# A change to a kernel

A Trainium2 kernel in raw Bass. Each change is traced through the code before it is run; then its result is given, and at the end why.

## The inputs

The reference program's inputs, by name, type and shape:

~~~text
x: float32 [32, 64, 128]
ctx_1024: float32 [32, 64, 128]
mask_SxS2_ik0: int32 [64, 64]
mask_Bx1x1xS2_if1: int32 [32, 1, 1, 64]
L0_xattn_sa_wq: float32 [128, 128]
L0_xattn_sa_bq: float32 [128]
L0_xattn_sa_wk: float32 [128, 128]
L0_xattn_sa_bk: float32 [128]
L0_xattn_sa_wv: float32 [128, 128]
L0_xattn_sa_bv: float32 [128]
L0_xattn_sa_wo: float32 [128, 128]
L0_xattn_sa_bo: float32 [128]
L0_xattn_ca_wq: float32 [128, 128]
L0_xattn_ca_bq: float32 [128]
L0_xattn_ca_wk: float32 [128, 128]
L0_xattn_ca_bk: float32 [128]
L0_xattn_ca_wv: float32 [128, 128]
L0_xattn_ca_bv: float32 [128]
L0_xattn_ca_wo: float32 [128, 128]
L0_xattn_ca_bo: float32 [128]
L0_xattn_ff_w1: float32 [128, 512]
L0_xattn_ff_b1: float32 [512]
L0_xattn_ff_w2: float32 [512, 128]
L0_xattn_ff_b2: float32 [128]
L0_xattn_g1: float32 [128]
L0_xattn_b1: float32 [128]
L0_xattn_g2: float32 [128]
L0_xattn_b2: float32 [128]
L0_xattn_g3: float32 [128]
L0_xattn_b3: float32 [128]
L0_ffn_Wr: float32 [128, 8]
L0_ffn_router_bias: float32 [8]
L0_ffn_Wg: float32 [4, 128, 64]
L0_ffn_Wu: float32 [4, 128, 64]
L0_ffn_Wd: float32 [4, 64, 128]
L0_ffn_conv_w: float32 [4, 1, 128]
L0_ffn_conv_b: float32 [128]
~~~

## The kernel

This version passes the check below. Parts that the changes do not touch are left out, as marked.

~~~python
from contextlib import ExitStack
import concourse.bass as bass
from concourse import mybir
F32 = mybir.dt.float32
BF16 = mybir.dt.bfloat16
I32 = mybir.dt.int32
U32 = mybir.dt.uint32
ALU = mybir.AluOpType
ACT = mybir.ActivationFunctionType
AX_X = mybir.AxisListType.X
P = 128
SEQ = 64
HEADS, DK = 16, 8
PAIRS = 2
TOK = PAIRS * P
BATCH = TOK // SEQ
ROWS = 4
HR = HEADS // ROWS
FF = 4
EXP, INNER = 4, 64
NE = 8
TAPS = 4
VW = DK + 1
NEG = -float(2 ** 100)
EPS = 1e-5
COLS = ["sa_bq", "sa_bk", "sa_bv", "ca_bq", "ca_bk", "ca_bv", "g1", "b1", "g2", "b2",
        "ff0", "ff1", "ff2", "ff3", "tap0", "tap1", "tap2", "tap3"]
ROWV = ["sa_bo", "g1", "b1", "ca_bo", "g2", "b2", "ff_b2", "g3", "b3", "conv_b"]
C_ID, C_HEAD, C_IOTA, C_PAIR, C_POW = 0, P, P + HR, P + HR + NE, P + HR + NE + P
C_END = C_POW + 2 * PAIRS
def program(nc, x, ctx, mask_self, mask_cross, wq_s, wk_s, wv_s, wo_s, wq_c, wk_c, wv_c, wo_c,
            w1, w2, wr, wg, wu, wd, cols_d, rows_d, rb_d, const_d, out):
    GROUPS = x.shape[0] * SEQ // TOK
    SCALE = float(DK) ** -0.5
    def by_group(a):
        return a.rearrange("b s d -> (b s) d").rearrange("(g p t) d -> g t p d", p=PAIRS, t=P)
    x_g, ctx_g, out_g = by_group(x), by_group(ctx), by_group(out)
    with ExitStack() as stack:
        def sb(name, shape, dt=F32):
            return stack.enter_context(nc.sbuf_tensor(name, shape, dt))
        def sem(name):
            return stack.enter_context(nc.semaphore(name))
        bank = [stack.enter_context(nc.psum_tensor(f"bank{i}", [P, 512], F32)) for i in range(8)]
        S_BANK, PT_BANK = bank[0:2], bank[2:4]
        O_BANK, PROJ, POST, FFB = bank[4:8]
        POST2 = POST[:, TOK:2 * TOK]
# ... lines 47 to 50 left out
        w1_sb = sb("w1_sb", [P, FF * P])
# ... lines 52 to 68 left out
        res2_b = sb("res2_b", [P, P])
# ... lines 70 to 72 left out
        def col(name):
            return cols[:, COLS.index(name):COLS.index(name) + 1]
        def row(name):
            return rows[:, ROWV.index(name), :]
        def pairs(r, n=PAIRS):
            return r.rearrange("p (a m) -> p a m", a=1).broadcast_to([P, n, r.shape[1]])
# ... lines 79 to 82 left out
        src_fm = {"S": sb("xnT", [P, TOK]), "C": sb("x1T", [P, TOK])}
        encT = sb("encT", [P, TOK])
        kv_fm = {"S": src_fm["S"], "C": encT}
        x2T = sb("x2T", [P, TOK])
# ... lines 87 to 96 left out
        LN = ("pre", "S", "C", "3", "4")
        y = {n: sb(f"y_{n}", [P, PAIRS, P]) for n in ("S", "C", "3")}
        z = {n: sb(f"z_{n}", [P, PAIRS, P]) for n in ("S", "C", "3", "4")}
        res = {n: sb(f"res_{n}", [P, PAIRS, P]) for n in ("S", "C", "3")}
# ... lines 101 to 105 left out
        hT = sb("hT", [P, FF, TOK])
        xb3 = sb("xb3", [P, PAIRS, P])
        xnew = sb("xnew", [P, PAIRS, P])
# ... lines 109 to 141 left out
        qk_done, v_done, q_ready = (both(n) for n in ("qk", "v", "q"))
        kT_ready, kbd_ready, vbd_ready = (both(n) for n in ("kT", "kbd", "vbd"))
        osum_step, o_ready, oT_done, oT_ready = (both(n) for n in ("osum", "o", "oTps", "oT"))
        y_done = {n: sem(f"yps_{n}") for n in ("S", "C", "3")}
        y_ready = {n: sem(f"y_{n}r") for n in ("S", "C", "3")}
        res_step = {n: sem(f"res_step_{n}") for n in ("S", "C", "3")}
        res_ready = {n: sem(f"res_{n}r") for n in ("S", "C", "3")}
# ... lines 149 to 154 left out
        zT_done = {n: sem(f"zTps_{n}") for n in LN}
        zT_ready = {n: sem(f"zT_{n}r") for n in LN}
        encT_done, encT_ready = sem("encTps"), sem("encT_ready")
        h_done = [sem("h_ps0"), sem("h_ps1")]
        h_ready = [sem("h_ready0"), sem("h_ready1")]
        xb3_ready, xz_step, xnew_ready, xnc_ready = (sem(n) for n in ("xb3", "xz_step", "xnew_r", "xnc_r"))
        logits_done, er_ready, route_step, cw_ready = (sem(n) for n in ("logits", "er", "route_step", "cw"))
# ... lines 162 to 165 left out
        hid_ready = [sem("hid0"), sem("hid1")]
        hidc_ready = [sem("hidc0"), sem("hidc1")]
        hidT_done, hidT_ready, acc_done = sem("hidTps"), sem("hidT_ready"), sem("acc")
        pass_ready, relu_ready, rest_ready, out_ready = (sem(n) for n in ("pass_ready", "relu", "rest", "out_sem"))
        def live(g):
            return not isinstance(g, int) or 0 <= g < GROUPS
        def follows(g):
            return not isinstance(g, int) or g >= 1
# ... lines 174 to 177 left out
        def two_back(ph, g, r):
            if r >= 2:
                return ph, ROWS * g + r - 1
            other, og = ("C", g - 2) if ph == "S" else ("S", g + 1)
            if not live(og):
                other, og = ph, g - 1
            return (other, ROWS * og + r + 3) if live(og) else None
        def parity(r):
            return r % 2
        PROJ_USES = [(q_ready["C"], -1), (hidT_ready, -4), (hid_ready[1], -3), (q_ready["S"], 1)]
        POST_USES = [(zT_ready["S"], -1), (encT_ready, -1), (oT_ready["C"], -2), (vbd_ready["C"], -1),
                     (y_ready["C"], -2), (zT_ready["pre"], 1), (zT_ready["4"], -3), (zT_ready["C"], -2),
                     (oT_ready["S"], 0), (vbd_ready["S"], 1), (y_ready["S"], 0)]
        FFB_USES = [(y_ready["3"], -3), (out_ready, -4), (er_ready, -3), (hid_ready[0], -3), (h_ready[0], -2),
                    (h_ready[1], -2)]
        def last_read(uses, n, t):
            for back in range(1, len(uses) + 1):
                m = n - back
                s, off = uses[m % len(uses)]
                g = t + off - (1 if m < 0 else 0)
                if live(g):
                    return s, g + 1
            return None
        def settle(eng):
            eng.wait_ge(first_loaded, 32)
        block = stack.enter_context(nc.Block())
        def run(eng, iteration):
            first, last = 4, GROUPS - 2
            for t in range(-1, first):
                iteration(t)
            with eng.Fori(first, last) as t:
                iteration(t)
            for t in range(last, GROUPS + 4):
                iteration(t)
        @block.sync
        def _(sp):
            def load_x(g):
                if follows(g):
                    sp.wait_ge(z_ready["pre"], g)
                sp.dma_start(x_tm[:], x_g[g]).then_inc(x_loaded, 16)
            def load_ctx(g):
                if follows(g):
                    sp.wait_ge(encT_done, g)
                sp.dma_start(ctx_tm[:], ctx_g[g]).then_inc(ctx_loaded, 16)
            def load_xres(g):
                if follows(g):
                    sp.wait_ge(xb3_ready, g)
                sp.dma_start(xres[:], x_g[g]).then_inc(xres_loaded, 16)
            load_x(0)
            sp.dma_start(cols[:], cols_d).then_inc(first_loaded, 16)
            sp.dma_start(w["S"]["k"][:], wk_s).then_inc(proj_loaded["S"], 16)
            sp.dma_start(msk_c[:], mask_cross.rearrange("(t b) i j k -> b t (i j k)", b=2)).then_inc(mask_loaded, 16)
            load_x(1)
            sp.dma_start(rows[:].rearrange("p a m -> p (a m)"),
                         rows_d.broadcast_to([P, len(ROWV) * P])).then_inc(rows_loaded, 16)
            sp.dma_start(rb[:], rb_d.broadcast_to([P, NE])).then_inc(rows_loaded, 16)
            for dst, a in ((w["S"]["o"], wo_s), (w["C"]["q"], wq_c), (w["C"]["k"], wk_c), (w["C"]["v"], wv_c),
                           (w["C"]["o"], wo_c)):
                sp.dma_start(dst[:], a).then_inc(proj_loaded["C"], 16)
            sp.dma_start(w1_sb[:], w1).then_inc(ffn_loaded, 16)
            sp.dma_start(w2_sb[:], w2.rearrange("(c p) n -> p c n", p=P)).then_inc(ffn_loaded, 16)
            sp.dma_start(wr_sb[:], wr).then_inc(mix_loaded, 16)
            sp.dma_start(wgu_sb[:, 0], wg.rearrange("e h i -> h e i")).then_inc(mix_loaded, 16)
            sp.dma_start(wgu_sb[:, 1], wu.rearrange("e h i -> h e i")).then_inc(mix_loaded, 16)
            sp.dma_start(wd_sb[:], wd.rearrange("(c e) i h -> (e i) c h", c=2)).then_inc(mix_loaded, 16)
            def iteration(t):
                if live(t):
                    load_ctx(t)
                if live(t - 2):
                    load_xres(t - 2)
                if live(t - 4):
                    sp.wait_ge(out_ready, t - 3)
                    sp.dma_start(out_g[t - 4], y_out[:]).then_inc(stored, 16)
                if live(t + 2) and not (isinstance(t, int) and t < 0):
                    load_x(t + 2)
            run(sp, iteration)
            sp.wait_ge(stored, 16 * GROUPS)
        @block.gpsimd
        def _(pool):
            def clear(ph, zeros, step):
                for buf in zeros:
                    last = nc.gpsimd.memset(buf[:], 0.0)
                last.then_inc(setup_step, 1)
                pool.wait_ge(setup_step, step)
                nc.gpsimd.memset(vbd[ph][0:SEQ, :, :, 0, DK:VW], 1.0)
                nc.gpsimd.memset(vbd[ph][SEQ:P, :, :, 1, DK:VW], 1.0).then_inc(pool_setup, 1)
            def late_setup():
                clear("C", (qz["C"], vbd["C"], z4T), 2)
                pool.wait_ge(pool_setup, 2)
                pool.wait_ge(rows_loaded, 32)
                nc.gpsimd.tensor_tensor(res1_b[:], row("b1"), row("ca_bo"), ALU.add)
                nc.gpsimd.tensor_tensor(res2_b[:], row("b2"), row("ff_b2"), ALU.add).then_inc(setup_step, 1)
                pool.wait_ge(setup_step, 3)
            clear("S", (qz["S"], vbd["S"]), 1)
            pool.wait_ge(pool_setup, 1)
            pool.wait_ge(first_loaded, 32)
            def residual_self(g):
                pool.wait_ge(z_ready["pre"], g + 1)
                if follows(g):
                    pool.wait_ge(y_ready["S"], g)
                nc.gpsimd.tensor_tensor(res["S"][:], xn[:], pairs(row("sa_bo")), ALU.add).then_inc(res_ready["S"], 1)
            def residual(n, frm, gain, bias, g):
                pool.wait_ge(z_ready[frm], g + 1)
                if follows(g):
                    pool.wait_ge(y_ready[n], g)
                nc.gpsimd.tensor_tensor(res[n][:], z[frm][:], pairs(gain), ALU.mult).then_inc(res_step[n], 1)
                pool.wait_ge(res_step[n], g + 1)
                nc.gpsimd.tensor_tensor(res[n][:], res[n][:], pairs(bias), ALU.add).then_inc(res_ready[n], 1)
            def roots(n, g):
                if n in ("pre", "4"):
                    pool.wait_ge(var_ready[n], g + 1)
                    src, power = var[n][:], const[:, C_POW + PAIRS:C_END]
                else:
                    pool.wait_ge(mean_done[n], g + 1)
                    src, power = mv[n][:, :, 1], const[:, C_POW:C_POW + PAIRS]
                if follows(g):
                    pool.wait_ge(z_ready[n], g)
                nc.gpsimd.tensor_tensor(root[n][:], src, power, ALU.pow).then_inc(root_ready[n], 1)
            def layer_output(g):
                pool.wait_ge(xres_loaded, 16 * (g + 1))
                if follows(g):
                    pool.wait_ge(xnew_ready, g)
                nc.gpsimd.tensor_tensor(xb3[:], xres[:], pairs(row("b3")), ALU.add).then_inc(xb3_ready, 1)
                pool.wait_ge(z_ready["3"], g + 1)
                if follows(g):
                    pool.wait_ge(z_ready["4"], g)
                nc.gpsimd.tensor_tensor(xnew[:], z["3"][:], pairs(row("g3")), ALU.mult).then_inc(xz_step, 1)
                pool.wait_ge(xz_step, g + 1)
                pool.wait_ge(xb3_ready, g + 1)
                nc.gpsimd.tensor_tensor(xnew[:], xnew[:], xb3[:], ALU.add).then_inc(xnew_ready, 1)
            def conv_bias(g):
                pool.wait_ge(xnew_ready, g + 1)
                if follows(g):
                    pool.wait_ge(pass_ready, g)
                nc.gpsimd.tensor_tensor(xnc[:], xnew[:], pairs(row("conv_b")), ALU.add).then_inc(xnc_ready, 1)
            def weigh_hidden(g):
                pool.wait_ge(cw_ready, g + 1)
                for p in range(PAIRS):
                    pool.wait_ge(hid_ready[p], g + 1)
                    if follows(g):
                        pool.wait_ge(hidT_done, g)
                    nc.gpsimd.tensor_tensor(
                        hidc[:, p].rearrange("p (e i) -> p e i", e=EXP), hid[:, p].rearrange("p (e i) -> p e i", e=EXP),
                        cwh[:, p].rearrange("p (e i) -> p e i", i=1).broadcast_to([P, EXP, INNER]),
                        ALU.mult).then_inc(hidc_ready[p], 1)
            def add_passes(g):
                pool.wait_ge(pass_ready, g + 1)
                pool.wait_ge(relu_ready, g + 1)
                if follows(g):
                    pool.wait_ge(out_ready, g)
                nc.gpsimd.tensor_tensor(rest[:], pass_x[:], pass_r[:], ALU.add).then_inc(rest_ready, 1)
            def iteration(t):
                if live(t):
                    residual_self(t)
                if live(t - 4):
                    weigh_hidden(t - 4)
                if live(t - 3):
                    roots("3", t - 3)
                    layer_output(t - 3)
                if live(t - 4):
                    add_passes(t - 4)
                if live(t + 1):
                    roots("pre", t + 1)
                if live(t - 3):
                    roots("4", t - 3)
                if live(t - 2):
                    roots("C", t - 2)
                if live(t - 1):
                    residual("C", "S", row("g1"), res1_b[:], t - 1)
                if live(t - 3):
                    conv_bias(t - 3)
                if live(t - 2):
                    residual("3", "C", row("g2"), res2_b[:], t - 2)
                if live(t):
                    roots("S", t)
                if isinstance(t, int) and t == -1:
                    late_setup()
            run(pool, iteration)
        @block.vector
        def _(dve):
            def chain(s, g, n, done=0):
                at = [done]
                def link(ins):
                    at[0] += 1
                    assert at[0] <= n
                    ins.then_inc(s, 1)
                    dve.wait_ge(s, g * n + at[0])
                return link
# ... lines 366 to 368 left out
            def late_setup():
                for b in range(2):
                    nc.vector.tensor_copy(pick_s[:, b * SEQ:(b + 1) * SEQ], const[0:SEQ, 0:SEQ])
                nc.vector.tensor_copy(pick_c[:], const[0:2, C_PAIR:C_PAIR + P])
                for k in range(TAPS):
                    nc.vector.tensor_scalar(diag[:, k, :], ident, col(f"tap{k}"), None, ALU.mult)
                dve.wait_ge(mask_loaded, 32)
                nc.vector.tensor_scalar(neg_s[:], msk_s[:], 0.0, NEG, ALU.is_equal, ALU.mult)
                nc.vector.tensor_scalar(neg_c[:], msk_c[:], 0.0, NEG, ALU.is_equal, ALU.mult).then_inc(dve_setup, 1)
                dve.wait_ge(rows_loaded, 32)
# ... lines 379 to 393 left out
            def moments(n, src, g):
                for p in range(PAIRS):
                    last = nc.vector.bn_stats(stats[n][:, p, :], src[:, p, :])
                unit = 16 if n == "pre" else 1
                last.then_inc(stats_done[n], unit)
                settle(dve)
                dve.wait_ge(stats_done[n], unit * (g + 1))
                for p in range(PAIRS):
                    last = nc.vector.bn_aggr(mv[n][:, p, :], stats[n][:, p, :])
                last.then_inc(mean_done[n], 1)
                if n in ("pre", "4"):
                    dve.wait_ge(mean_done[n], g + 1)
                    nc.vector.tensor_scalar(var[n][:], mv[n][:, :, 1], EPS, None, ALU.add).then_inc(var_ready[n], 1)
            def normalise(n, src, dst, g, used, times=1):
                dve.wait_ge(root_ready[n], g + 1)
                scale = root[n]
                if n not in ("pre", "4"):
                    link = chain(inv_step[n], g, 2)
                    link(nc.vector.tensor_scalar(inv[n][:], root[n][:], EPS, None, ALU.add))
                    link(nc.vector.reciprocal(inv[n][:], inv[n][:]))
                    scale = inv[n]
                for s in used:
                    if follows(g):
                        dve.wait_ge(s, g)
                for p in range(PAIRS):
                    last = nc.vector.tensor_scalar(dst[:, p, :], src[:, p, :], mv[n][:, p, 0:1], scale[:, p:p + 1],
                                                   ALU.subtract, ALU.mult)
                last.then_inc(z_ready[n], 1)
            def post_moments(n, psum, g):
                dve.wait_ge(y_done[n], g + 1)
                dve.wait_ge(res_ready[n], g + 1)
                nc.vector.tensor_tensor(y[n][:].rearrange("p a m -> p (a m)"), psum[:, 0:TOK],
                                        res[n][:].rearrange("p a m -> p (a m)"), ALU.add).then_inc(y_ready[n], 1)
                dve.wait_ge(y_ready[n], g + 1)
                moments(n, y[n], g)
            def heads_out(ph, g):
                o = O_BANK[:, 0:2 * HEADS * VW].rearrange("p (h c) -> p h c", c=VW)
                dve.wait_ge(pv_done[ph], ROWS * (g + 1))
                nc.vector.reciprocal(rsum[ph][:], o[:, :, DK]).then_inc(osum_step[ph], 1)
                dve.wait_ge(osum_step[ph], g + 1)
                if follows(g):
                    dve.wait_ge(oT_done[ph], g)
                nc.vector.tensor_tensor(
                    o_tm[ph][:].rearrange("p a (h d) -> p (a h) d", d=DK), o[:, :, 0:DK],
                    rsum[ph][:].rearrange("p (h d) -> p h d", d=1).broadcast_to([P, 2 * HEADS, DK]),
                    ALU.mult).then_inc(o_ready[ph], 1)
# ... lines 440 to 446 left out
            def route_best(g):
                link = chain(route_step, g, 9)
                dve.wait_ge(er_ready, g + 1)
                if follows(g):
                    dve.wait_ge(pass_ready, g)
                link(nc.vector.tensor_scalar(score[:], e_r[:], 1.0, None, ALU.add))
                link(nc.vector.reciprocal(score[:], score[:]))
                nc.vector.tensor_tensor(biased[:], score[:], pairs(rb[:]), ALU.add).then_inc(biased_done, 1)
                settle(dve)
                dve.wait_ge(biased_done, g + 1)
                for p in range(PAIRS):
                    last = nc.vector.max(top[:, p, :], biased[:, p, :])
                last.then_inc(top_done, 1)
                settle(dve)
                dve.wait_ge(top_done, g + 1)
                for p in range(PAIRS):
                    last = nc.vector.max_index(topi[:, p, :], top[:, p, :], biased[:, p, :])
                last.then_inc(topi_done, 1)
# ... lines 465 to 483 left out
            def gates(g, psums):
                for p in (1, 0):
                    dve.wait_ge(th_ready[p], g + 1)
                    nc.vector.scalar_tensor_tensor(out=sig[:, p], in0=th[:, p], scalar=1.0, in1=psums[p][:, 0:TOK],
                                                   op0=ALU.add, op1=ALU.mult).then_inc(gate_step[p], 1)
                for p in (1, 0):
                    dve.wait_ge(gate_step[p], g + 1)
                    if follows(g):
                        dve.wait_ge(hidc_ready[p], g)
                    nc.vector.tensor_tensor(hid[:, p], psums[p][:, TOK:2 * TOK], sig[:, p],
                                            ALU.mult).then_inc(hid_ready[p], 1)
            def passes(g):
                dve.wait_ge(xnc_ready, g + 1)
                dve.wait_ge(cw_ready, g + 1)
                if follows(g):
                    dve.wait_ge(rest_ready, g)
                for p in range(PAIRS):
                    last = nc.vector.scalar_tensor_tensor(out=pass_x[:, p], in0=z["4"][:, p], scalar=c46[:, p:p + 1],
                                                          in1=xnc[:, p], op0=ALU.mult, op1=ALU.add)
                last.then_inc(pass_ready, 1)
            def finish(g):
                dve.wait_ge(acc_done, g + 1)
                dve.wait_ge(rest_ready, g + 1)
                if follows(g):
                    dve.wait_ge(stored, 16 * g)
                nc.vector.tensor_tensor(y_out[:].rearrange("p a m -> p (a m)"), FFB[:, 0:TOK],
                                        rest[:].rearrange("p a m -> p (a m)"), ALU.add).then_inc(out_ready, 1)
            def iteration(t):
                soften(t, 0)
                if live(t - 4):
                    route_weights(t - 4)
                if live(t - 3):
                    post_moments("3", FFB, t - 3)
                soften(t, 1)
                if live(t - 2):
                    heads_out("C", t - 2)
                if live(t - 3):
                    normalise("3", y["3"], z["3"], t - 3, (xnew_ready,))
                if live(t + 1):
                    dve.wait_ge(x_loaded, 16 * (t + 2))
                    moments("pre", x_tm, t + 1)
                soften(t, 2)
                if live(t - 1):
                    spread_keys("C", t - 1)
                if live(t - 3):
                    dve.wait_ge(xnew_ready, t - 2)
                    moments("4", xnew, t - 3)
                soften(t, 3)
                if live(t - 4):
                    passes(t - 4)
                if live(t + 1):
                    normalise("pre", x_tm, xn, t + 1, (zT_done["pre"], res_ready["S"]))
                if isinstance(t, int) and t == -1:
                    late_setup()
                if live(t - 3):
                    normalise("4", xnew, z["4"], t - 3, (zT_done["4"], pass_ready, relu_ready))
                if live(t - 2):
                    post_moments("C", POST, t - 2)
                soften(t, 4)
                if live(t - 2):
                    normalise("C", y["C"], z["C"], t - 2, (zT_done["C"], res_ready["3"]))
                if live(t - 4):
                    finish(t - 4)
                soften(t, 5)
                if live(t):
                    heads_out("S", t)
                if live(t - 3):
                    gates(t - 3, (FFB, PROJ))
                soften(t, 6)
                if live(t + 1):
                    spread_keys("S", t + 1)
                soften(t, 7)
                if live(t):
                    post_moments("S", POST, t)
                if live(t - 3):
                    route_best(t - 3)
                if live(t):
                    normalise("S", y["S"], z["S"], t, (zT_done["S"], res_ready["C"]))
            run(dve, iteration)
        @block.scalar
        def _(act):
            def load_weights():
                act.dma_start(const[:], const_d).then_inc(first_loaded, 16)
                act.dma_start(w["S"]["q"][:], wq_s).then_inc(proj_loaded["S"], 16)
                act.dma_start(w["S"]["v"][:], wv_s).then_inc(proj_loaded["S"], 16)
                act.dma_start(msk_s[:], mask_self).then_inc(mask_loaded, 16)
                nc.scalar.preload_act_table_set("exp_and_others")
            load_weights()
            def exponentials(t, c):
                ph, g, r = slot(t, c)
                if not live(g):
                    return
                b, back = parity(c), two_back(ph, g, r)
                act.wait_ge(shift_done[ph], ROWS * g + r + 1)
                nc.scalar.activation(prob[:, b, :], prob[:, b, :], ACT.Exp).then_inc(exp_done[ph], 1)
            def copy_probT(t, c):
                ph, g, r = slot(t, c)
                if not live(g):
                    return
                b, back = parity(c), two_back(ph, g, r)
                act.wait_ge(probT_done[ph], ROWS * g + r + 1)
                if back:
                    act.wait_ge(pv_done[back[0]], back[1])
                nc.scalar.activation(probT[:, b, :], PT_BANK[b][:], ACT.Copy).then_inc(probT_copied[ph], 1)
            def keys_queries(ph, g):
# ... lines 589 to 604 left out
            def values(ph, g):
                act.wait_ge(v_done[ph], g + 1)
                if follows(g):
                    act.wait_ge(pv_done[ph], ROWS * g)
                for h in range(2):
                    rng = slice(h * SEQ, (h + 1) * SEQ)
                    last = nc.scalar.activation(
                        vbd[ph][rng, :, :, h, 0:DK].rearrange("p b j d -> p (b j) d"),
                        POST2[rng, :].rearrange("p (b d) -> p b d", d=DK), ACT.Copy)
                last.then_inc(vbd_ready[ph], 1)
            def heads_fm(ph, g):
                act.wait_ge(oT_done[ph], g + 1)
                if follows(g):
                    act.wait_ge(y_done[ph], g)
                nc.scalar.activation(oT[ph][:], POST[:, 0:TOK], ACT.Identity,
                                     bias=col("sa_bv" if ph == "S" else "ca_bv")).then_inc(oT_ready[ph], 1)
            def to_fm(n, dst, g, used, gain=None, bias=None):
                act.wait_ge(zT_done[n], g + 1)
                for s in used:
                    if follows(g):
                        act.wait_ge(s, g)
                if gain is None:
                    nc.scalar.activation(dst[:], POST[:, 0:TOK], ACT.Copy).then_inc(zT_ready[n], 1)
                else:
                    nc.scalar.activation(dst[:], POST[:, 0:TOK], ACT.Identity, bias=col(bias),
                                         scale=col(gain)).then_inc(zT_ready[n], 1)
            def context_fm(g):
                act.wait_ge(encT_done, g + 1)
                if follows(g):
                    act.wait_ge(v_done["C"], g)
                nc.scalar.activation(encT[:], POST2, ACT.Copy).then_inc(encT_ready, 1)
            def hidden(half, g):
                act.wait_ge(h_done[half], g + 1)
                if follows(g):
                    act.wait_ge(y_done["3"], g)
                for c in range(2):
                    last = nc.scalar.activation(hT[:, 2 * half + c, :], FFB[:, c * TOK:(c + 1) * TOK], ACT.Relu,
                                                bias=col(f"ff{2 * half + c}"))
                last.then_inc(h_ready[half], 1)
            def mixture_fm(g):
                act.wait_ge(zT_done["4"], g + 1)
                if follows(g):
                    act.wait_ge(acc_done, g)
                nc.scalar.activation(z4T[:, :, TAPS - 1:], POST2.rearrange("p (b s) -> p b s", b=BATCH),
                                     ACT.Copy).then_inc(zT_ready["4"], 1)
            def router_exp(g):
                act.wait_ge(logits_done, g + 1)
                if follows(g):
                    act.wait_ge(cw_ready, g)
                nc.scalar.activation(e_r[:].rearrange("p a m -> p (a m)"), FFB[:, 0:PAIRS * NE], ACT.Exp,
                                     scale=-1.0).then_inc(er_ready, 1)
            def gate_tanh(g, p, psum):
                act.wait_ge(gu_done[p], g + 1)
                if follows(g):
                    act.wait_ge(hid_ready[p], g)
                nc.scalar.activation(th[:, p], psum[:, 0:TOK], ACT.Tanh, scale=0.5).then_inc(th_ready[p], 1)
            def relu_pass(g):
                act.wait_ge(cw_ready, g + 1)
                if follows(g):
                    act.wait_ge(rest_ready, g)
                for p in range(PAIRS):
                    last = nc.scalar.activation(pass_r[:, p], z["4"][:, p], ACT.Relu, scale=cw[:, p, EXP + 3:EXP + 4])
                last.then_inc(relu_ready, 1)
            def hidden_fm(g):
                act.wait_ge(hidT_done, g + 1)
                if follows(g):
                    act.wait_ge(acc_done, g)
                nc.scalar.activation(hidT[:].rearrange("p a c t -> p (a c t)"), PROJ[:], ACT.Copy).then_inc(hidT_ready, 1)
            def iteration(t):
                copy_probT(t, -1)
                exponentials(t, 0)
                if live(t - 1):
                    to_fm("S", src_fm["C"], t - 1, (qk_done["C"],), "g1", "b1")
                    context_fm(t - 1)
                copy_probT(t, 0)
                exponentials(t, 1)
                if live(t - 1):
                    keys_queries("C", t - 1)
                copy_probT(t, 1)
                exponentials(t, 2)
                if live(t - 2):
                    heads_fm("C", t - 2)
                if live(t - 1):
                    values("C", t - 1)
                if live(t - 4):
                    hidden_fm(t - 4)
                    relu_pass(t - 4)
                copy_probT(t, 2)
                exponentials(t, 3)
                copy_probT(t, 3)
                exponentials(t, 4)
                if live(t + 1):
                    to_fm("pre", src_fm["S"], t + 1, (v_done["S"],))
                if live(t - 3):
                    mixture_fm(t - 3)
                copy_probT(t, 4)
                exponentials(t, 5)
                if live(t - 3):
                    router_exp(t - 3)
                    gate_tanh(t - 3, 1, PROJ)
                    gate_tanh(t - 3, 0, FFB)
                if live(t - 2):
                    to_fm("C", x2T, t - 2, (h_done[1],), "g2", "b2")
                copy_probT(t, 5)
                exponentials(t, 6)
                if live(t + 1):
                    keys_queries("S", t + 1)
                if live(t):
                    heads_fm("S", t)
                if live(t - 2):
                    hidden(0, t - 2)
                if live(t + 1):
                    values("S", t + 1)
                copy_probT(t, 6)
                exponentials(t, 7)
                if live(t - 2):
                    hidden(1, t - 2)
            run(act, iteration)
        @block.tensor
        def _(pe):
            mm = nc.tensor.matmul
            pe.wait_ge(first_loaded, 32)
            def scores(t, c):
                ph, g, r = slot(t, c)
                if not live(g):
                    return
                s, back = S_BANK[parity(c)], two_back(ph, g, r)
# ... lines 732 to 735 left out
                if back:
                    pe.wait_ge(shift_done[back[0]], back[1])
                if ph == "S":
                    mm(s[:].rearrange("p (h k) -> p h k", k=SEQ), pick_s[:],
# ... lines 740 to 792 left out
            def attend(t, c):
                scores(t, c)
                turn_probs(t, c - 1)
                heads(t, c - 2)
            def transpose_pairs(dst, src, s):
                for p in range(PAIRS):
                    last = nc.tensor.transpose(dst[:, p * P:(p + 1) * P], src[:, p], ident)
                last.then_inc(s, 1)
            def project_qk(ph, g, t, use):
                if isinstance(t, int):
                    pe.wait_ge(proj_loaded[ph], 48 if ph == "S" else 80)
                read = last_read(PROJ_USES, use, t)
                if read:
                    pe.wait_ge(*read)
                pe.wait_ge(zT_ready["pre" if ph == "S" else "S"], g + 1)
                if ph == "C":
                    pe.wait_ge(encT_ready, g + 1)
                mm(PROJ[:, 0:TOK], w[ph]["q"][:], src_fm[ph][:], start=True, stop=True)
                mm(PROJ[:, TOK:2 * TOK], w[ph]["k"][:], kv_fm[ph][:], start=True, stop=True).then_inc(qk_done[ph], 1)
            def project_v(ph, g, t, use):
                if isinstance(t, int):
                    pe.wait_ge(proj_loaded[ph], 48 if ph == "S" else 80)
                read = last_read(POST_USES, use, t)
                if read:
                    pe.wait_ge(*read)
                pe.wait_ge(zT_ready["pre"] if ph == "S" else encT_ready, g + 1)
                wv = w[ph]["v"][:].rearrange("p (j h d) -> p h j d", h=2, d=DK)
                for b in range(BATCH):
                    for h in range(2):
                        last = mm(POST2[h * SEQ:(h + 1) * SEQ, b * SEQ:(b + 1) * SEQ].rearrange("p (j d) -> p j d", d=DK),
                                  kv_fm[ph][:, b * SEQ:(b + 1) * SEQ], wv[:, h], start=True, stop=True)
                last.then_inc(v_done[ph], 1)
            def heads_to_fm(ph, g, t, use):
                read = last_read(POST_USES, use, t)
                if read:
                    pe.wait_ge(*read)
                pe.wait_ge(o_ready[ph], g + 1)
                transpose_pairs(POST, o_tm[ph], oT_done[ph])
            def output_product(ph, g, t, use):
                if isinstance(t, int):
                    pe.wait_ge(proj_loaded["C"], 80)
                read = last_read(POST_USES, use, t)
                if read:
                    pe.wait_ge(*read)
                pe.wait_ge(oT_ready[ph], g + 1)
                for p in range(PAIRS):
                    last = mm(POST[:, p * P:(p + 1) * P], oT[ph][:, p * P:(p + 1) * P], w[ph]["o"][:],
                              start=True, stop=True)
                last.then_inc(y_done[ph], 1)
            def z_to_fm(n, src, dst, uses, g, t, use):
                read = last_read(uses, use, t)
                if read:
                    pe.wait_ge(*read)
                pe.wait_ge(z_ready[n], g + 1)
                transpose_pairs(dst, src, zT_done[n])
            def context_to_fm(g, t, use):
                read = last_read(POST_USES, use, t)
                if read:
                    pe.wait_ge(*read)
                pe.wait_ge(ctx_loaded, 16 * (g + 1))
                transpose_pairs(POST2, ctx_tm, encT_done)
            def ffn_in(half, g, t, use):
                if isinstance(t, int):
                    pe.wait_ge(ffn_loaded, 32)
                read = last_read(FFB_USES, use, t)
                if read:
                    pe.wait_ge(*read)
                pe.wait_ge(zT_ready["C"], g + 1)
                for c in range(2):
                    k = 2 * half + c
                    last = mm(FFB[:, c * TOK:(c + 1) * TOK], w1_sb[:, k * P:(k + 1) * P], x2T[:], start=True, stop=True)
                last.then_inc(h_done[half], 1)
            def ffn_out(g, t, use):
                read = last_read(FFB_USES, use, t)
                if read:
                    pe.wait_ge(*read)
                pe.wait_ge(h_ready[1], g + 1)
                for p in range(PAIRS):
                    for k in range(FF):
                        last = mm(FFB[:, p * P:(p + 1) * P], hT[:, k, p * P:(p + 1) * P], w2_sb[:, k, :],
                                  start=k == 0, stop=k == FF - 1)
                last.then_inc(y_done["3"], 1)
            def tokens4(p, b, k):
                return z4T[:, 2 * p + b, k:k + SEQ]
            def logits(g, t, use):
                if isinstance(t, int):
                    pe.wait_ge(mix_loaded, 64)
                read = last_read(FFB_USES, use, t)
                if read:
                    pe.wait_ge(*read)
                pe.wait_ge(zT_ready["4"], g + 1)
                for p in range(PAIRS):
                    for b in range(2):
                        last = mm(FFB[b * SEQ:(b + 1) * SEQ, p * NE:(p + 1) * NE], tokens4(p, b, TAPS - 1), wr_sb[:],
                                  start=True, stop=True)
                last.then_inc(logits_done, 1)
            def gate_up(p, dst, uses, g, t, use):
                read = last_read(uses, use, t)
                if read:
                    pe.wait_ge(*read)
                for b in range(2):
                    last = mm(dst[b * SEQ:(b + 1) * SEQ, :], tokens4(p, b, TAPS - 1),
                              wgu_sb[:].rearrange("p a e i -> p (a e i)"), start=True, stop=True)
                last.then_inc(gu_done[p], 1)
            def hidden_to_fm(g, t, use):
                read = last_read(PROJ_USES, use, t)
                if read:
                    pe.wait_ge(*read)
                for p in range(PAIRS):
                    pe.wait_ge(hidc_ready[p], g + 1)
                    for c in range(2):
                        last = nc.tensor.transpose(PROJ[:, (2 * p + c) * P:(2 * p + c + 1) * P],
                                                   hidc[:, p, c * P:(c + 1) * P], ident)
                last.then_inc(hidT_done, 1)
            def convolve(g, t, use):
                read = last_read(FFB_USES, use, t)
                if read:
                    pe.wait_ge(*read)
                for p in range(PAIRS):
                    for b in range(2):
                        for k in range(TAPS):
                            mm(FFB[b * SEQ:(b + 1) * SEQ, p * P:(p + 1) * P], tokens4(p, b, k), diag[:, k, :],
                               start=p == 0 and k == 0, stop=False, skip_group_check=True)
            def mix(g):
                pe.wait_ge(hidT_ready, g + 1)
                for p in range(PAIRS):
                    for c in range(2):
                        last = mm(FFB[:, p * P:(p + 1) * P], hidT[:, p, c, :], wd_sb[:, c, :], start=False,
                                  stop=c == 1, skip_group_check=True)
                last.then_inc(acc_done, 1)
            def iteration(t):
                attend(t, 0)
                if live(t - 3):
                    ffn_out(t - 3, t, 0)
                if live(t - 1):
                    context_to_fm(t - 1, t, 0)
                    z_to_fm("S", z["S"], POST, POST_USES, t - 1, t, 0)
                attend(t, 1)
                if live(t - 1):
                    project_qk("C", t - 1, t, 0)
                attend(t, 2)
                if live(t - 4):
                    convolve(t - 4, t, 1)
                if live(t - 1):
                    project_v("C", t - 1, t, 2)
                if live(t - 2):
                    heads_to_fm("C", t - 2, t, 2)
                if live(t - 4):
                    hidden_to_fm(t - 4, t, 1)
                attend(t, 3)
                if live(t - 2):
                    output_product("C", t - 2, t, 4)
                if live(t - 4):
                    mix(t - 4)
                attend(t, 4)
                if live(t - 3):
                    z_to_fm("4", z["4"], POST2, POST_USES, t - 3, t, 5)
                if live(t + 1):
                    z_to_fm("pre", xn, POST, POST_USES, t + 1, t, 5)
                attend(t, 5)
                if live(t - 3):
                    logits(t - 3, t, 2)
                    gate_up(1, PROJ, PROJ_USES, t - 3, t, 2)
                    gate_up(0, FFB, FFB_USES, t - 3, t, 3)
                if live(t - 2):
                    z_to_fm("C", z["C"], POST, POST_USES, t - 2, t, 7)
                attend(t, 6)
                if live(t + 1):
                    project_qk("S", t + 1, t, 3)
                if live(t - 2):
                    ffn_in(0, t - 2, t, 4)
                if live(t + 1):
                    project_v("S", t + 1, t, 8)
                if live(t):
                    heads_to_fm("S", t, t, 8)
                attend(t, 7)
                if live(t - 2):
                    ffn_in(1, t - 2, t, 5)
                if live(t):
                    output_product("S", t, t, 10)
            run(pe, iteration)
def constants():
    import numpy as np
    c = np.zeros((P, C_END), np.float32)
    c[:, C_ID:C_ID + P] = np.eye(P)
    for p in range(P):
        c[p, C_HEAD + p % 32 // DK] = 1
    c[:, C_IOTA:C_IOTA + NE] = np.arange(NE)
    for b in range(2):
        c[b, C_PAIR + b * SEQ:C_PAIR + (b + 1) * SEQ] = 1
    c[:, C_POW:C_POW + PAIRS] = 0.5
    c[:, C_POW + PAIRS:C_END] = -0.5
    return c
def kernel(**inputs):
# ... lines 987 to 1004 left out
    for name, a in arrays.items():
        arrays[name] = a = np.ascontiguousarray(a)
        args[name] = nc.dram_tensor(name, a.shape, mybir.dt.from_np(a.dtype), kind="ExternalInput").ap()
    args["out"] = nc.dram_tensor("out", i["x"].shape, F32, kind="ExternalOutput").ap()
# ... lines 1009 to 1012 left out
~~~

## The check

Each version is built for the chip and then run in the instruction-level simulator with its race detector on. The run must end, and the outputs must be finite and agree with the reference within bounds. A version can fail by a data race, a semaphore race, a deadlock, NaN or inf, wrong values, a read of memory that it has not written, or a refusal by the build. The simulator fills memory that was never written with NaN and refuses most reads of bytes that still belong to an earlier tile.

## Change 1, to the kernel above

~~~diff
--- before.py
+++ after.py
@@ -184,31 +184,35 @@
             return (other, ROWS * og + r + 3) if live(og) else None
         def parity(r):
             return r % 2
-        PROJ_USES = [(q_ready["C"], -1), (hidT_ready, -4), (hid_ready[1], -3), (q_ready["S"], 1)]
-        POST_USES = [(zT_ready["S"], -1), (encT_ready, -1), (oT_ready["C"], -2), (vbd_ready["C"], -1),
-                     (y_ready["C"], -2), (zT_ready["pre"], 1), (zT_ready["4"], -3), (zT_ready["C"], -2),
-                     (oT_ready["S"], 0), (vbd_ready["S"], 1), (y_ready["S"], 0)]
-        FFB_USES = [(y_ready["3"], -3), (out_ready, -4), (er_ready, -3), (hid_ready[0], -3), (h_ready[0], -2),
-                    (h_ready[1], -2)]
+        PROJ_USES = ([(q_ready["C"], -1), (hidT_ready, -4), (hid_ready[1], -3), (q_ready["S"], 1)],
+                     [(hidT_ready, -4), (h_ready[1], -2), (hid_ready[1], -3)])
+        POST_USES = ([(zT_ready["S"], -1), (encT_ready, -1), (oT_ready["C"], -2), (vbd_ready["C"], -1),
+                      (y_ready["C"], -2), (zT_ready["pre"], 1), (zT_ready["4"], -3), (zT_ready["C"], -2),
+                      (oT_ready["S"], 0), (vbd_ready["S"], 1), (y_ready["S"], 0)],
+                     [(oT_ready["C"], -2), (y_ready["C"], -2), (zT_ready["4"], -3), (zT_ready["C"], -2)])
+        FFB_USES = ([(y_ready["3"], -3), (out_ready, -4), (er_ready, -3), (hid_ready[0], -3), (h_ready[0], -2),
+                     (h_ready[1], -2)],
+                    [(y_ready["3"], -3), (out_ready, -4), (h_ready[0], -2), (er_ready, -3), (hid_ready[0], -3)])
         def last_read(uses, n, t):
-            for back in range(1, len(uses) + 1):
-                m = n - back
-                s, off = uses[m % len(uses)]
-                g = t + off - (1 if m < 0 else 0)
-                if live(g):
-                    return s, g + 1
+            for back in range(3):
+                order = uses[1 if isinstance(t, int) and t - back > GROUPS else 0]
+                for s, off in reversed(order[:n] if back == 0 else order):
+                    if live(t - back + off):
+                        return s, t - back + off + 1
             return None
         def settle(eng):
             eng.wait_ge(first_loaded, 32)
         block = stack.enter_context(nc.Block())
-        def run(eng, iteration):
+        def run(eng, iteration, drain):
             first, last = 4, GROUPS - 2
             for t in range(-1, first):
                 iteration(t)
             with eng.Fori(first, last) as t:
                 iteration(t)
-            for t in range(last, GROUPS + 4):
+            for t in range(last, GROUPS + 1):
                 iteration(t)
+            for t in range(GROUPS + 1, GROUPS + 4):
+                drain(t)
         @block.sync
         def _(sp):
             def load_x(g):
@@ -250,7 +254,7 @@
                     sp.dma_start(out_g[t - 4], y_out[:]).then_inc(stored, 16)
                 if live(t + 2) and not (isinstance(t, int) and t < 0):
                     load_x(t + 2)
-            run(sp, iteration)
+            run(sp, iteration, iteration)
             sp.wait_ge(stored, 16 * GROUPS)
         @block.gpsimd
         def _(pool):
@@ -352,7 +356,23 @@
                     roots("S", t)
                 if isinstance(t, int) and t == -1:
                     late_setup()
-            run(pool, iteration)
+            def drain(t):
+                if live(t - 4):
+                    weigh_hidden(t - 4)
+                if live(t - 3):
+                    roots("3", t - 3)
+                    layer_output(t - 3)
+                if live(t - 2):
+                    roots("C", t - 2)
+                if live(t - 3):
+                    roots("4", t - 3)
+                if live(t - 4):
+                    add_passes(t - 4)
+                if live(t - 2):
+                    residual("3", "C", row("g2"), res2_b[:], t - 2)
+                if live(t - 3):
+                    conv_bias(t - 3)
+            run(pool, iteration, drain)
         @block.vector
         def _(dve):
             def chain(s, g, n, done=0):
@@ -519,6 +539,8 @@
                     heads_out("C", t - 2)
                 if live(t - 3):
                     normalise("3", y["3"], z["3"], t - 3, (xnew_ready,))
+                if live(t - 4):
+                    passes(t - 4)
                 if live(t + 1):
                     dve.wait_ge(x_loaded, 16 * (t + 2))
                     moments("pre", x_tm, t + 1)
@@ -529,8 +551,6 @@
                     dve.wait_ge(xnew_ready, t - 2)
                     moments("4", xnew, t - 3)
                 soften(t, 3)
-                if live(t - 4):
-                    passes(t - 4)
                 if live(t + 1):
                     normalise("pre", x_tm, xn, t + 1, (zT_done["pre"], res_ready["S"]))
                 if isinstance(t, int) and t == -1:
@@ -559,7 +579,31 @@
                     route_best(t - 3)
                 if live(t):
                     normalise("S", y["S"], z["S"], t, (zT_done["S"], res_ready["C"]))
-            run(dve, iteration)
+            def drain(t):
+                if live(t - 2):
+                    heads_out("C", t - 2)
+                if live(t - 4):
+                    route_weights(t - 4)
+                if live(t - 3):
+                    post_moments("3", FFB, t - 3)
+                    normalise("3", y["3"], z["3"], t - 3, (xnew_ready,))
+                if live(t - 4):
+                    passes(t - 4)
+                if live(t - 2):
+                    post_moments("C", POST, t - 2)
+                if live(t - 3):
+                    dve.wait_ge(xnew_ready, t - 2)
+                    moments("4", xnew, t - 3)
+                if live(t - 2):
+                    normalise("C", y["C"], z["C"], t - 2, (zT_done["C"], res_ready["3"]))
+                if live(t - 3):
+                    normalise("4", xnew, z["4"], t - 3, (zT_done["4"], pass_ready, relu_ready))
+                if live(t - 4):
+                    finish(t - 4)
+                if live(t - 3):
+                    route_best(t - 3)
+                    gates(t - 3, (FFB, PROJ))
+            run(dve, iteration, drain)
         @block.scalar
         def _(act):
             def load_weights():
@@ -633,12 +677,12 @@
                 if follows(g):
                     act.wait_ge(v_done["C"], g)
                 nc.scalar.activation(encT[:], POST2, ACT.Copy).then_inc(encT_ready, 1)
-            def hidden(half, g):
+            def hidden(half, g, psum):
                 act.wait_ge(h_done[half], g + 1)
                 if follows(g):
                     act.wait_ge(y_done["3"], g)
                 for c in range(2):
-                    last = nc.scalar.activation(hT[:, 2 * half + c, :], FFB[:, c * TOK:(c + 1) * TOK], ACT.Relu,
+                    last = nc.scalar.activation(hT[:, 2 * half + c, :], psum[:, c * TOK:(c + 1) * TOK], ACT.Relu,
                                                 bias=col(f"ff{2 * half + c}"))
                 last.then_inc(h_ready[half], 1)
             def mixture_fm(g):
@@ -707,19 +751,35 @@
                     to_fm("C", x2T, t - 2, (h_done[1],), "g2", "b2")
                 copy_probT(t, 5)
                 exponentials(t, 6)
+                if live(t - 2):
+                    hidden(0, t - 2, FFB)
+                if live(t):
+                    heads_fm("S", t)
                 if live(t + 1):
                     keys_queries("S", t + 1)
-                if live(t):
-                    heads_fm("S", t)
-                if live(t - 2):
-                    hidden(0, t - 2)
-                if live(t + 1):
                     values("S", t + 1)
                 copy_probT(t, 6)
                 exponentials(t, 7)
                 if live(t - 2):
-                    hidden(1, t - 2)
-            run(act, iteration)
+                    hidden(1, t - 2, FFB)
+            def drain(t):
+                copy_probT(t, -1)
+                if live(t - 2):
+                    heads_fm("C", t - 2)
+                if live(t - 4):
+                    hidden_fm(t - 4)
+                    relu_pass(t - 4)
+                if live(t - 3):
+                    mixture_fm(t - 3)
+                if live(t - 2):
+                    to_fm("C", x2T, t - 2, (h_done[1],), "g2", "b2")
+                    hidden(0, t - 2, FFB)
+                    hidden(1, t - 2, PROJ)
+                if live(t - 3):
+                    router_exp(t - 3)
+                    gate_tanh(t - 3, 1, PROJ)
+                    gate_tanh(t - 3, 0, FFB)
+            run(act, iteration, drain)
         @block.tensor
         def _(pe):
             mm = nc.tensor.matmul
@@ -851,16 +911,17 @@
                     pe.wait_ge(*read)
                 pe.wait_ge(ctx_loaded, 16 * (g + 1))
                 transpose_pairs(POST2, ctx_tm, encT_done)
-            def ffn_in(half, g, t, use):
+            def ffn_in(half, dst, uses, g, t, use):
                 if isinstance(t, int):
                     pe.wait_ge(ffn_loaded, 32)
-                read = last_read(FFB_USES, use, t)
+                read = last_read(uses, use, t)
                 if read:
                     pe.wait_ge(*read)
                 pe.wait_ge(zT_ready["C"], g + 1)
                 for c in range(2):
                     k = 2 * half + c
-                    last = mm(FFB[:, c * TOK:(c + 1) * TOK], w1_sb[:, k * P:(k + 1) * P], x2T[:], start=True, stop=True)
+                    last = mm(dst[:, c * TOK:(c + 1) * TOK], w1_sb[:, k * P:(k + 1) * P], x2T[:],
+                              start=True, stop=True)
                 last.then_inc(h_done[half], 1)
             def ffn_out(g, t, use):
                 read = last_read(FFB_USES, use, t)
@@ -931,14 +992,13 @@
                 if live(t - 1):
                     project_qk("C", t - 1, t, 0)
                 attend(t, 2)
-                if live(t - 4):
-                    convolve(t - 4, t, 1)
                 if live(t - 1):
                     project_v("C", t - 1, t, 2)
                 if live(t - 2):
                     heads_to_fm("C", t - 2, t, 2)
                 if live(t - 4):
                     hidden_to_fm(t - 4, t, 1)
+                    convolve(t - 4, t, 1)
                 attend(t, 3)
                 if live(t - 2):
                     output_product("C", t - 2, t, 4)
@@ -957,20 +1017,41 @@
                 if live(t - 2):
                     z_to_fm("C", z["C"], POST, POST_USES, t - 2, t, 7)
                 attend(t, 6)
+                if live(t - 2):
+                    ffn_in(0, FFB, FFB_USES, t - 2, t, 4)
                 if live(t + 1):
                     project_qk("S", t + 1, t, 3)
-                if live(t - 2):
-                    ffn_in(0, t - 2, t, 4)
-                if live(t + 1):
                     project_v("S", t + 1, t, 8)
                 if live(t):
                     heads_to_fm("S", t, t, 8)
                 attend(t, 7)
                 if live(t - 2):
-                    ffn_in(1, t - 2, t, 5)
+                    ffn_in(1, FFB, FFB_USES, t - 2, t, 5)
                 if live(t):
                     output_product("S", t, t, 10)
-            run(pe, iteration)
+            def drain(t):
+                attend(t, 0)
+                if live(t - 3):
+                    ffn_out(t - 3, t, 0)
+                attend(t, 1)
+                if live(t - 2):
+                    heads_to_fm("C", t - 2, t, 0)
+                    output_product("C", t - 2, t, 1)
+                if live(t - 4):
+                    convolve(t - 4, t, 1)
+                    hidden_to_fm(t - 4, t, 0)
+                    mix(t - 4)
+                if live(t - 3):
+                    z_to_fm("4", z["4"], POST2, POST_USES, t - 3, t, 2)
+                if live(t - 2):
+                    z_to_fm("C", z["C"], POST, POST_USES, t - 2, t, 3)
+                    ffn_in(0, FFB, FFB_USES, t - 2, t, 2)
+                    ffn_in(1, PROJ, PROJ_USES, t - 2, t, 1)
+                if live(t - 3):
+                    logits(t - 3, t, 3)
+                    gate_up(1, PROJ, PROJ_USES, t - 3, t, 2)
+                    gate_up(0, FFB, FFB_USES, t - 3, t, 4)
+            run(pe, iteration, drain)
 def constants():
     import numpy as np
     c = np.zeros((P, C_END), np.float32)
~~~

### Trace

1. Hunks, in order.
- PROJ_USES, POST_USES and FFB_USES become pairs of lists (steady, drain). `last_read` walks t, t-1, t-2.
- `run` takes `drain` and calls it for t = GROUPS+1..GROUPS+3. Sync passes `iteration` twice.
- Pool, DVE, ACT and PE each get a `drain`.
- DVE `passes` moves to just after `normalise("3")`.
- ACT `hidden` takes a psum. The late ACT order becomes hidden(0), heads_fm S, keys_queries S, values S.
- PE `ffn_in` takes a bank and a list, and `ffn_in(0)` precedes `project_qk("S")`. `convolve` follows `hidden_to_fm`.
- In the drain, the second FFN half goes to PROJ.

2. Does `last_read` still name the newest reader when t is a loop register? `live` is then true. For use n > 0, `reversed(order[:n])` gives order[n-1]. For n = 0 the slice is empty and back = 1 gives the last entry with g = t-1+off. These are the old values, so the loop body keeps its waits.

3. First trips.
- t=-1: `project_v("S",0)` with use 8 skips the dead entries and finds `zT_ready["pre"]`, (−1)+1 = 0, wait ≥ 1.
- t=0: `z_to_fm("pre",1)` with use 5 finds nothing at t=0. At t=-1 it skips `y_ready["S"]` (g=-1) and takes `vbd_ready["S"]` ≥ 1.
- t=3: `gate_up(1)` with use 2 has hidT at g=-1, dead, and takes `q_ready["C"]` ≥ 3, the newest PROJ reader.

No returned entry names an event before t=-1, since the largest offset is 1.

4. Steady ACT reorder: can `heads_fm("S",t)` ahead of `keys_queries` lock up? It needs oT_done. PE `heads_to_fm` comes after ffn_in(0), project_qk and project_v.
- project_qk waits for hid_ready[1] of t-3, from DVE `gates`, whose tanh ACT has already issued.
- project_v waits for zT_ready C, issued earlier by ACT.
- ffn_in(0) waits for hid_ready[0].
- o_ready S comes from `heads_out`, before `gates` on DVE.

None needs q_ready S or vbd_ready S of t+1. The DVE consumer `spread_keys("S",t+1)` follows `gates`. No cycle.

5. POST there: project_v writes POST2 before heads_to_fm writes POST on PE, and the Trainium skill states that matmuls complete in program order. ACT reads only after oT_done, when both writes are complete. output_product, use 10, waits for vbd_ready S, the later ACT reader. The bank is closed.

6. Convolve after hidden_to_fm: the first needs y_ready["3"] ≥ t-2, the second hidc_ready and q_ready C. `mix` still follows both, so the `start=p == 0 and k == 0` clearing of FFB bits still precedes the accumulation. ACT `hidden_fm` needs only hidT_done.

7. `passes(t-4)` earlier: xnc comes from Pool in iteration t-1, and rest_ready ≥ t-4 from add_passes(t-5), also in t-1. c46 is behind cw_ready, after route_weights in this trip. Is z["4"] visible without its own wait? cw_ready follows er_ready, logits, zT_ready["4"] and z_ready["4"]. Normalise 4 of t-3 still comes later. This closes.

8. Last steady trip, t=G (G = GROUPS). S work of groups t and t+1 is dead. `project_qk("C",G-1)`, use 0, looks at t=G-1: q_ready S (g=G) is dead, so hid_ready[1] of G-4, ≥ G-3. That is the true last PROJ use.

9. Does the drain lose attention work? heads_out places C(t-1) in slots 4..7, with heads two slots behind. At t=G+1 PE keeps attend 0 and 1, which cover turn_probs(t,-1), heads(t,-2) and heads(t,-1). ACT keeps copy_probT(t,-1). All later slots are dead. `soften` and `slot` are left out; exponentials(t,c) waits for shift_done of the same slot, which agrees with soften not trailing.

10. PE drain at t=G+1, bank by bank.
- FFB: ffn_out(G-2) waits h_ready[1] ≥ G-1. convolve waits y_ready 3 ≥ G-1. ffn_in(0,G-1), use 2, waits out_ready ≥ G-2. logits, use 3, waits h_ready[0] ≥ G. gate_up(0), use 4, waits er_ready ≥ G-1.
- PROJ: hidden_to_fm waits hid_ready[1] ≥ G-2. ffn_in(1), use 1, waits hidT_ready ≥ G-2. gate_up(1), use 2, waits h_ready[1] ≥ G.
- POST: heads_to_fm waits zT_ready C ≥ G-1 (S entries dead). output_product waits oT_ready. z_to_fm 4 waits y_ready C ≥ G. z_to_fm C waits zT_ready 4 ≥ G-1.

Each is the last reader of that bank, so the bank collisions that the Trainium skill's PSUM page describes are excluded.

11. Does the t=G+1 drain lock up?
- DVE: heads_out, route_weights(G-3), post_moments 3, then normalise 3, which needs Pool roots 3. Pool's preceding weigh_hidden needs cw_ready, already issued.
- passes needs xnc from trip G. post_moments C needs res_ready C of G-1, also from trip G.
- moments 4 needs layer_output, which follows z_ready 3. xres(G-2) was loaded by sync at t=G.
- Pool roots C then roots 4: DVE produces mean C, then var 4, before normalise C. The order agrees.
- normalise 4 needs relu_ready ≥ G-2. ACT relu_pass(G-3) follows hidden_fm(G-3), which waits only on PE work reached by then.
- finish needs add_passes, which needs pass and relu. ffn_in(0) then runs, ACT hidden 0 and 1 follow, and logits, tanh, route_best and gates end the trip.

No backward edge.

12. Does mixture_fm(G-2) overwrite z4T under convolve(G-3)? `act.wait_ge(acc_done, g)` with g=G-2 requires mix(G-3), which follows convolve on PE. x2T is guarded by h_done[1] ≥ G-1, and hT by y_done 3 ≥ G-1. Both counts are reached.

13. t=G+2:
- ffn_out looks at drain list t=G+1: hid_ready[0] ≥ G-1.
- z_to_fm 4 finds C entries dead, so zT_ready C ≥ G.
- logits skips h_ready[0] and waits out_ready ≥ G-1.
- gate_up(1) waits hidT_ready ≥ G-1.
- passes(G-2) has conv_bias(G-2) from the end of the previous Pool drain.

t=G+3: convolve(G-1) skips y_ready 3 (g=G) and finds hid_ready[0] ≥ G. finish(G-1) lets sync store group G-1, so stored reaches 16·G.

14. Were waits dropped with the omitted calls? Everything missing from the drains has g = t-1, t or t+1, dead at t ≥ G+1. residual 3(G-1), roots C(G-1) and conv_bias remain. `cw` reuse in the left-out part of route_weights follows normalise 4, which waits for relu of the previous group.

15. Operands: hidden(1) reads PROJ on ACT and ffn_in writes 256-column halves of that bank, within its 512 fp32. Each is legal.

16. No fault survives. The riskiest access is ffn_in(1) writing PROJ in the drain; `hidT_ready` ≥ G-2 before it and `h_ready[1]` ≥ G before gate_up(1) close it. What remains open includes the hidden `soften` and `slot`. The forecast is a pass.

Verdict before the run: it passes the check (chance of passing: 86 in 100).

### Result

The version passed the check.

## Why change 1 passed

A near version deadlocked:

~~~text
DeadlockException: Deadlock detected!
simulate(): machine quiescent with 10 timeline(s) still parked — deadlock:
  The program has branches, so an instruction said to be still to come may never run.
  Core 0: DVE is stuck at I-1809 (Reciprocal, kernel.py:452): pv_C (Sem127) is 30 and must be >= 32. Everything found on this core that adds to it has run; PE I-4915 (Matmult, kernel.py:847) is the last in program order.
  Core 0: SP is stuck at I-145 (DMACopy, kernel.py:229): xb3 (Sem206) is 6 and must be >= 7. PL I-475 (TensorTensor, kernel.py:304) would add 1, but comes 7 instructions after I-465, where PL is stuck; 1 more instruction would add to it.
[cut]
~~~

From that version to this one:

~~~diff
--- before.py
+++ after.py
@@ -764,4 +764,5 @@
                     hidden(1, t - 2, FFB)
             def drain(t):
+                copy_probT(t, -1)
                 if live(t - 2):
                     heads_fm("C", t - 2)
@@ -1030,6 +1031,8 @@
                     output_product("S", t, t, 10)
             def drain(t):
+                attend(t, 0)
                 if live(t - 3):
                     ffn_out(t - 3, t, 0)
+                attend(t, 1)
                 if live(t - 2):
                     heads_to_fm("C", t - 2, t, 0)
~~~

The place most easily broken is the tail of attention. `run` sends the trips from GROUPS+1 on to `drain`, which drops nearly all attention calls. But `attend(t, c)` calls `heads(t, c - 2)`, so the last two rows of the last cross group fall into the first drain trip. This version keeps `attend(t, 0)` and `attend(t, 1)` on PE, and `copy_probT(t, -1)` on ACT.

The near version lacks all three. DVE's drain opens with `heads_out("C", t - 2)`, which waits `pv_done[ph]` for `ROWS * (g + 1)`. The message shows pv_C at 30 of 32. With ROWS = 4 that is g = 7, which implies 8 groups and t = 9. Two rows are missing: the two `heads` calls that the two `attend` calls reach. Every increment found had run, so the wait could never be met.

SP's stall follows. `load_xres(7)` wants xb3 at 7, but Pool is stuck before `layer_output(6)`. Pool is likely in `weigh_hidden`, which needs `cw_ready`, since `route_weights` stands behind the blocked `heads_out` on DVE.

The rule comes from the code and the message: a count awaited must be reached by increments that are issued. The drain's bank waits hold because `last_read` uses the drain lists for trips past GROUPS, matching the drain's bank order.

On a chip. No chip run of this version is shown, and a pass in the simulator leaves that open.

The trace in hindsight. The forecast was right. Step 9 decided it: it asked whether the drain loses attention work, and named `heads(t,-2)` and `heads(t,-1)` as the calls kept. The near run's 30 of 32 agrees with those two rows. One detail of step 6 is false, without effect: `hidden_fm` needs more than hidT_done, since after the first group it also waits `acc_done` for `g`, which `mix` of the previous trip supplies. Recounted with 8 groups, step 10's waits hold at t = 9: `ffn_in(1)` waits `hidT_ready` for 6, `gate_up(1)` waits `h_ready[1]` for 8, and `heads_to_fm` waits `zT_ready["C"]` for 7. Step 9 rested on the left-out `slot`, `soften`, `turn_probs` and `heads`, and step 14 partly on the left-out part of `route_weights`. The pass settles these doubts for the simulator only; step 16 ranked the PROJ write above this tail as the riskiest place.

To carry over. When a pipelined loop's last trips get a trimmed body, list each call that works on an earlier slot or group, and check that its remaining increments are still issued before the counts that the trimmed body waits for.
